# A change to a kernel

A Trainium2 kernel in raw Bass. Each change is traced through the code before it is run; then its result is given, and at the end why.

## The inputs

From the reference program:

~~~python
kernel_name = 'mk_xattn_ffn_d2_seqx_r4_4a0068'
~~~

The reference program's inputs, by name, type and shape:

~~~text
x: float32 [16, 256, 256]
ctx_1024: float32 [16, 256, 256]
mask_Bx1xSxS2_ik1: int32 [16, 1, 256, 256]
L0_xattn_W_out: float32 [256, 256]
L0_xattn_b_out: float32 [256]
L0_ffn_w1: float32 [1024, 256]
L0_ffn_b1: float32 [1024]
L0_ffn_w2: float32 [256, 1024]
L0_ffn_b2: float32 [256]
L1_xattn_Wq: float32 [256, 256]
L1_xattn_bq: float32 [256]
L1_xattn_Wk: float32 [256, 256]
L1_xattn_bk: float32 [256]
L1_xattn_Wv: float32 [256, 256]
L1_xattn_bv: float32 [256]
L1_xattn_Wo: float32 [256, 256]
L1_xattn_bo: float32 [256]
L1_ffn_Wfc_s: float32 [256, 1024]
L1_ffn_bfc_s: float32 [1024]
L1_ffn_Wproj_s: float32 [1024, 256]
L1_ffn_bproj_s: float32 [256]
L1_ffn_Wr: float32 [256, 8]
L1_ffn_Wfc: float32 [8, 256, 1024]
L1_ffn_bfc: float32 [8, 1024]
L1_ffn_Wproj: float32 [8, 1024, 256]
L1_ffn_bproj: float32 [8, 256]
~~~

## The kernel

This version passes the check below. Parts that the changes do not touch are left out, as marked.

~~~python
from contextlib import ExitStack
import concourse.bass as bass
from concourse import mybir
F32 = mybir.dt.float32
F16 = mybir.dt.float16
BF16 = mybir.dt.bfloat16
I32 = mybir.dt.int32
ALU = mybir.AluOpType
ACT = mybir.ActivationFunctionType
AX = mybir.AxisListType
P = 128
STAGE_FROM = 0
STAGE_TO = 9
def wait(eng, sem, value):
    if isinstance(value, int) and value <= 0:
        return
    eng.wait_ge(sem, value)
def wait_apart(eng, passed, sem, value):
    if isinstance(value, int):
        return wait(eng, sem, value)
    eng.wait_ge(sem, value)
    eng.sem_inc(passed, 1)
class Shape:
    def __init__(self, d):
        self.NB, self.S, self.D = d["x"].shape
        self.NQ = self.S // P
# ... lines 27 to 32 stand in the diff
                        ("rstd", [P, NT]), ("nmr", [P, NT])):
        m[name] = ctx.enter_context(nc.sbuf_tensor(name, shape, F32))
# ... lines 35 to 40 left out
def ln_vector(v, m, X, NT, D, number):
# ... lines 42 to 60 left out
    link(v.tensor_tensor(ln_a[:], ln_a[:], ln_b[:], ALU.mult))
# ... lines 62 to 68 stand in the diff
    SPLIT = 4 * DH
    UNITS = NQ * HP
    SCALE = 1.0 / D ** 0.5
    with ExitStack() as ctx:
        def sb(name, shape, dt=F32):
            return ctx.enter_context(nc.sbuf_tensor(name, shape, dt))
        def sem(name):
            return ctx.enter_context(nc.semaphore(name))
# ... lines 77 to 96 left out
        p_hi = [sb(f"p_hi{s}", [P, 2, NQ, P], F16) for s in range(4)]
        p_lo = [sb(f"p_lo{s}", [P, 2, NQ, P], F16) for s in range(4)]
# ... lines 99 to 104 stand in the diff
        s_mask = [sem(f"mask_in{s}") for s in range(2)]
# ... lines 106 to 130 left out
        s_oT = sem("oT_ready")
# ... lines 132 to 137 stand in the diff
        psum_fill = bank[6]
# ... lines 139 to 143 left out
        def at(b, u, lag):
# ... lines 145 to 149 left out
        def walk(eng, pre, tick):
            pre(0, 0)
            for b in range(2):
                for u in range(UNITS):
                    tick(b, u, b % 2)
            with eng.Fori(1, NB // 2 - 1) as i:
                for s in range(2):
                    for u in range(UNITS):
                        tick(2 * i + s, u, s)
            for b in range(NB - 2, NB):
                for u in range(UNITS):
                    tick(b, u, b % 2)
            for u in range(UNITS - 1):
                tick(NB, u, 0)
        @block.sync
        def _(sp):
            sp.dma_start(ident[:], d["ident"]).then_inc(s_const, 16)
# ... lines 167 to 170 left out
            sp.dma_start(bo_bc[:], d["L0_xattn_b_out"].rearrange("(a n) -> a n", a=1).to_broadcast([P, D])).then_inc(s_const, 16)
            def load(b, s):
                wait(sp, s_klo, b - 1)
# ... lines 174 to 184 stand in the diff
            pool.tensor_copy(ident16[:], ident[:]).then_inc(s_id16, 1)
# ... lines 186 to 188 left out
            def pre(b, s):
                b1 = b + 1
                pool.wait_ge(s_ctx[s], 8 * (b - s) + 16)
                wait_apart(pool, s_passed_p, s_PV, UNITS * (b - 1))
                pool.tensor_copy(k_split[s][:, :, :, 0, :], ctx_rows[s][:].rearrange("p t (h e) -> p t h e", h=H)).then_inc(s_khi, 1)
                pool.wait_ge(s_khi, b1)
# ... lines 195 to 200 left out
                wait_apart(pool, s_passed_p, s_fillT, 4 * (b - 1))
# ... lines 202 to 205 left out
                pool.wait_ge(s_qhi, b1)
                pool.tensor_tensor(q_split[s][:, :, :, 2, :], q_rows[s][:].rearrange("p t (h e) -> p t h e", h=H),
                                   q_split[s][:, :, :, 0, :], ALU.subtract).then_inc(s_qlo, 1)
                wait_apart(pool, s_passed_p, s_qlo, b1)
# ... lines 210 to 220 stand in the diff
            act.preload_act_table(ACT.Exp)
            def pre(b, s):
                pass
            def tick(b, u, s):
                w = at(b, u, 0)
                if w:
# ... lines 227 to 230 left out
                    for j in range(2):
                        h = 2 * (u % HP) + j
                        ins = act.activation(probs[p][:, j, :], scores[p][:, j, :], ACT.Exp, bias=neg_max[p][:, j:j + 1],
                                             scale=SCALE, accum_out=row_sum[u // HP][:, h:h + 1])
# ... lines 235 to 396 left out
def quant_mlp(nc, d, g, X, ident, banks):
    NT, D = g.NT, g.D
    FF = d["L0_ffn_w1"].shape[0]
    J = FF // P
    KC = D // P
    TPC = 4
    NC = NT // TPC
    CW = TPC * P
    with ExitStack() as ctx:
        def sb(name, shape, dt=F32):
            return ctx.enter_context(nc.sbuf_tensor(name, shape, dt))
        def sem(name):
            return ctx.enter_context(nc.semaphore(name))
        ln = g.ln
        xn = sb("xn", [P, NT, D])
# ... lines 412 to 414 left out
        w1 = sb("w1", [P, J, D])
        w2 = sb("w2", [P, KC, FF])
# ... lines 417 to 420 left out
        b1 = sb("b1", [P, J])
# ... lines 422 to 448 left out
        hf = [sb(f"hf{i}", [P, 2, CW]) for i in range(2)]
# ... lines 450 to 624 left out
        def _(v):
# ... lines 626 to 714 left out
            def output(c, i, first):
                v.wait_ge(m_y, c + 1)
                if not first:
                    v.wait_ge(m_xa, c - 1)
                v.tensor_tensor(y[i][:], banks[2][:].rearrange("p (t c) -> p t c", t=TPC),
                                scale2[:].rearrange("p (t c) -> p t c", t=1).to_broadcast([P, TPC, D]), ALU.mult).then_inc(m_ys, 1)
# ... lines 721 to 727 left out
            with v.Fori(2, NC // 2) as n:
                hidden(2 * n, 0, False)
                output(2 * n - 1, 1, False)
# ... lines 731 to 738 stand in the diff
    TOPK = 6
    BIG = 1e30
    with ExitStack() as ctx:
        def sb(name, shape, dt=F32):
            return ctx.enter_context(nc.sbuf_tensor(name, shape, dt))
        def sem(name):
            return ctx.enter_context(nc.semaphore(name))
# ... lines 746 to 780 left out
        first = sb("first", [NB, 1])
        top = sb("top", [NB, 1])
        total = sb("total", [NB, 1])
# ... lines 784 to 798 stand in the diff
# ... lines 799 to 827 left out
        def walk(eng, tick):
            for b in range(2):
                tick(b, b)
            with eng.Fori(1, NB // 2 - 1) as i:
                for s in range(2):
                    tick(2 * i + s, s)
            for b in range(NB - 2, NB + 1):
                tick(b, b % 2)
        def known(b):
            return isinstance(b, int)
        @block.sync
        def _(sp):
# ... lines 840 to 844 left out
            sp.dma_start(bo2_bc[:], d["L1_xattn_bo"].rearrange("(a n) -> a n", a=1).to_broadcast([P, D])).then_inc(c_w, 16)
# ... lines 846 to 851 left out
# ... lines 852 to 889 stand in the diff
            for q in range(4):
                for k in range(NQ):
                    n = NB // 4
                    src = bass.AP(tensor=lag_dram.tensor, offset=q * n * 2 * S + S - P - k * P, ap=[[1, P], [2 * S, n], [1, S]])
                    sp.dma_start(mixT[:, q * n:(q + 1) * n, k, :], src).then_inc(c_mx[q], 16)
# ... lines 895 to 897 left out
        def _(pool):
# ... lines 899 to 905 left out
            with pool.Fori(0, NT) as T:
# ... lines 907 to 917 stand in the diff
                if not (known(b) and b >= NB):
                    act.wait_ge(c_pr, b + 1)
                    wait(act, c_df, b - 1)
# ... lines 921 to 935 stand in the diff
        @block.tensor
        def _(pe):
# ... lines 938 to 1014 left out
        def _(v):
# ... lines 1016 to 1027 left out
            def copy_zf(b):
# ... lines 1029 to 1043 stand in the diff
                for t in range(NQ):
                    T = NQ * b + t
                    ins = v.tensor_scalar(xr[s][:, t, :], X[:, T, :], ln["rstd"][:, bass.ts(T, 1)], ln["nmr"][:, bass.ts(T, 1)],
                                          ALU.mult, ALU.add)
                ins.then_inc(c_xr, 1)
            def products(b, s):
                v.wait_ge(c_xf, b + 1)
                wait(v, c_sm, b - 1)
# ... lines 1052 to 1098 left out
            with v.Fori(0, NT // 4) as i:
                for q in range(4):
                    T = 4 * i + q
                    v.wait_ge(c_mo, T + 1)
                    v.tensor_tensor(X[:, T, :], X[:, T, :], banks[q][:, 0:D], ALU.add).then_inc(c_xa, 1)
def moe(nc, d, g, X, ident, banks, halves_dram):
    NB, S, D, NQ, NT = g.NB, g.S, g.D, g.NQ, g.NT
    NE, _, F = d["L1_ffn_Wfc"].shape
    KC, J = D // P, F // P
    SLOT = 256
    ST = SLOT // P
    PICKS = 2
    NSLOT = (PICKS * NT * P + NE * (SLOT - 1)) // SLOT
    MOST = NT * P // SLOT
# ... lines 1113 to 1118 stand in the diff
        def sem(name):
            return ctx.enter_context(nc.semaphore(name))
        slots_x = nc.dram_tensor("slots_x", [NSLOT * SLOT, D], F32).ap()
# ... lines 1122 to 1128 stand in the diff
        ones = sb("moe_ones", [P, P])
# ... lines 1130 to 1132 left out
        lT = [sb(f"lT{i}", [NE, 4 * P]) for i in range(2)]
# ... lines 1134 to 1138 left out
        base = sb("moe_base", [P, NT, NE])
        peak = [sb(f"moe_peak{i}", [P, NT]) for i in range(PICKS)]
        pick = sb("moe_pick", [P, NT])
        gate = [sb(f"gate{i}", [P, NT]) for i in range(PICKS)]
# ... lines 1143 to 1146 left out
        start = sb("start", [P, NE + 1])
# ... lines 1148 to 1173 stand in the diff
        e_p = sem("prefix_in_psum")
# ... lines 1175 to 1193 stand in the diff
        block = ctx.enter_context(nc.Block())
        def walk(eng, tick):
            for s in range(2):
                tick(s, s)
            with eng.Fori(1, NSLOT // 2) as i:
                for p in range(2):
                    tick(2 * i + p, p)
            for s in range(2 * (NSLOT // 2), NSLOT + 1):
                tick(s, s % 2)
# ... lines 1203 to 1208 stand in the diff
            sp.dma_start(before[:], d["before"]).then_inc(e_c, 16)
# ... lines 1210 to 1256 stand in the diff
            pool.wait_ge(e_set, 1)
            pool.memset(ones[:], 1.0).then_inc(e_set, 1)
            pool.wait_ge(e_pos, PICKS)
            pool.wait_ge(e_zero, 16)
            for T in range(NT):
# ... lines 1262 to 1267 stand in the diff
                for q in range(PICKS):
# ... lines 1269 to 1336 stand in the diff
            for c in range(NT // TPC):
# ... lines 1338 to 1434 stand in the diff
                ins.then_inc(e_v, 1)
# ... lines 1436 to 1441 left out
            v.wait_ge(e_lt, NT // TPC)
# ... lines 1443 to 1462 left out
            while step < NT:
# ... lines 1464 to 1466 left out
                src, step, n = dst, 2 * step, n + 1
# ... lines 1468 to 1474 left out
            v.tensor_scalar(slot_e[:], slot_ef[:], 1.0, None, ALU.subtract).then_inc(e_slot, 1)
            link(v.tensor_tensor(base[:], src[:], total[:], ALU.subtract))
            link(v.tensor_tensor(base[:].rearrange("p t e -> p (t e)"), base[:].rearrange("p t e -> p (t e)"), banks[2][:, 0:NT * NE], ALU.add))
            link(v.scalar_tensor_tensor(base[:], over(start[:, 0:NE], full, 1), float(SLOT), base[:], ALU.mult, ALU.add))
            for q in range(PICKS):
# ... lines 1480 to 1511 stand in the diff
    with ExitStack() as ctx:
# ... lines 1513 to 1515 left out
        X = ctx.enter_context(nc.sbuf_tensor("X", [P, g.NT, g.D], F32))
        ident = ctx.enter_context(nc.sbuf_tensor("ident", [P, P], F32))
        banks = [ctx.enter_context(nc.psum_tensor(f"banks{i}", [P, 1024], F32)) for i in range(4)]
# ... lines 1519 to 1527 stand in the diff
    with ExitStack() as ctx:
        s_out = ctx.enter_context(nc.semaphore("out_stored"))
        block = ctx.enter_context(nc.Block())
        @block.sync
        def _(sp):
            sp.dma_start(out.rearrange("b (t p) c -> p (b t) c", p=P), X[:]).then_inc(s_out, 16)
            sp.wait_ge(s_out, 16)
# ... lines 1535 to 1546 left out
    scale = 1.0 / (S * D)
# ... lines 1548 to 1561 left out
    SLOT = 256
# ... lines 1563 to 1586 left out
    NE, D, F = arrays["L1_ffn_Wfc"].shape
# ... lines 1588 to 1591 left out
    shape = arrays["x"].shape
# ... lines 1593 to 1596 left out
~~~

## The check

Each version is built for the chip and then run in the instruction-level simulator with its race detector on. The run must end, and the outputs must be finite and agree with the reference within bounds. A version can fail by a data race, a semaphore race, a deadlock, NaN or inf, wrong values, a read of memory that it has not written, or a refusal by the build. The simulator fills memory that was never written with NaN and refuses most reads of bytes that still belong to an earlier tile. The race detector takes semaphore waits and drains, with what follows from them, as order. Queue order serves between TensorE's matmuls and transposes, except in the row-tile case below; on another engine it does not order a compute instruction's write after an earlier compute instruction's read, whatever the distance. It also counts as data races, when nothing orders them, two engines on one PSUM bank and 32-partition quadrant, reads included; two matmuls from different row tiles of one tiling mode into one bank and quadrant; and two Pool instructions in which different Q7 cores both read or both write the same 16 partitions, the cores being counted from each operand's start partition. A wait on an engine's compute instruction covers its earlier compute instructions. Most reads of SBUF or PSUM bytes last written under another tensor's name are refused, padding included.

## Change 1, to the kernel above

~~~diff
--- before.py
+++ after.py
@@ -27,6 +27,7 @@
         self.NT = self.NB * self.NQ
 EPS = 1e-5
 LN_STEPS = 12
+WSCALE = 256.0
 def ln_memory(ctx, nc, NT):
     m = {}
     for name, shape in (("stats", [P, NT, 6]), ("ln_a", [P, NT]), ("ln_b", [P, NT]), ("ln_std", [P, NT]),
@@ -62,7 +63,7 @@
     link(v.tensor_scalar(ln_a[:], ln_a[:], -0.5, 1.5, ALU.mult, ALU.add))
     link(v.tensor_tensor(rstd[:], rstd[:], ln_a[:], ALU.mult))
     link(v.scalar_tensor_tensor(nmr[:], nmr[:], -0.5, rstd[:], ALU.mult, ALU.mult))
-def attention(nc, d, g, X, ident, banks):
+def attention(nc, d, g, X, ident, banks, halves_dram):
     NB, S, D, NQ, NT = g.NB, g.S, g.D, g.NQ, g.NT
     H, DH = 16, 16
     HP = H // 2
@@ -99,6 +100,10 @@
         o_sum = sb("o_sum", [P, H, DH])
         o_rows = [sb(f"o_rows{s}", [P, D]) for s in range(2)]
         oT = sb("oT", [P, 2, P])
+        NE, _, F = d["L1_ffn_Wfc"].shape
+        HALF = D * F // P
+        w_in = [sb(f"w_in{s}", [P, HALF]) for s in range(2)]
+        w_cut = [sb(f"w_cut{s}", [P, 2, HALF], F16) for s in range(2)]
         s_const = sem("const_in")
         s_x = sem("x_in")
         s_ctx = [sem(f"ctx_in{s}") for s in range(2)]
@@ -132,6 +137,9 @@
         s_op = sem("projected")
         s_xadd = sem("x_added")
         s_passed_v, s_passed_p = g.passed_vector, g.passed_pool
+        s_wi = [sem(f"moe_half_in{s}") for s in range(2)]
+        s_wc = sem("moe_half_cut")
+        s_ws = [sem(f"moe_half_stored{s}") for s in range(2)]
         psum_s = bank[0:2]
         psum_t = bank[2:4]
         psum_o = bank[4:6]
@@ -174,11 +182,35 @@
                 sp.dma_start(ctx_rows[s][:], ctx_view[:, b, :, :]).then_inc(s_ctx[s], 16)
                 wait(sp, s_mb, b - 1)
                 sp.dma_start(mask_int[s][:], mask_view[:, b, :, :]).then_inc(s_mask[s], 16)
+            def load_half(e, s):
+                wait(sp, s_wc, 3 * (2 * e + s - 1))
+                if isinstance(e, int) and e == NE:
+                    src = (d["L1_ffn_Wfc_s"].rearrange("(k p) f -> p k f", p=P) if s == 0 else
+                           d["L1_ffn_Wproj_s"].rearrange("(j p) c -> p j c", p=P))
+                else:
+                    src = (d["L1_ffn_Wfc"][bass.ds(e, 1)].rearrange("o (k p) f -> p (o k) f", p=P) if s == 0 else
+                           d["L1_ffn_Wproj"][bass.ds(e, 1)].rearrange("o (j p) c -> p (o j) c", p=P))
+                sp.dma_start(w_in[s][:].rearrange("p (k f) -> p k f", k=src.shape[1]), src).then_inc(s_wi[s], 16)
+            def store_half(e, s):
+                sp.wait_ge(s_wc, 3 * (2 * e + s + 1))
+                sp.dma_start(halves_dram[bass.ds(2 * e + s, 1)].rearrange("o p n -> p (o n)"),
+                             w_cut[s][:].rearrange("p a n -> p (a n)")).then_inc(s_ws[s], 16)
             for b in range(2):
                 load(b, b)
+                load_half(0, b)
             with sp.Fori(1, NB // 2) as i:
                 for s in range(2):
                     load(2 * i + s, s)
+                    load_half(i, s)
+                    store_half(i - 1, s)
+            for e in range(NB // 2, NE + 1):
+                for s in range(2):
+                    load_half(e, s)
+                    store_half(e - 1, s)
+            for s in range(2):
+                store_half(NE, s)
+            for s in range(2):
+                sp.wait_ge(s_ws[s], 16 * (NE + 1))
         @block.gpsimd
         def _(pool):
             pool.wait_ge(s_const, 48)
@@ -210,11 +242,23 @@
                 for t in range(NQ):
                     ins = pool.tensor_copy(q_split[s][:, t, :, 1:4:2, :], q_split[s][:, t, :, 0:3:2, :])
                 ins.then_inc(s_qdup, 1)
+            def cut(n, s):
+                wait_apart(pool, s_passed_p, s_wi[s], 8 * (n - s) + 16)
+                wait_apart(pool, s_passed_p, s_ws[s], 8 * (n - s))
+                pool.tensor_scalar(w_in[s][:], w_in[s][:], WSCALE, None, ALU.mult).then_inc(s_wc, 1)
+                wait_apart(pool, s_passed_p, s_wc, 3 * n + 1)
+                pool.tensor_copy(w_cut[s][:, 0, :], w_in[s][:]).then_inc(s_wc, 1)
+                pool.wait_ge(s_wc, 3 * n + 2)
+                pool.tensor_tensor(w_cut[s][:, 1, :], w_in[s][:], w_cut[s][:, 0, :], ALU.subtract).then_inc(s_wc, 1)
             for b in range(2):
                 pre(b, b)
+                cut(b, b)
             with pool.Fori(1, NB // 2) as i:
                 for s in range(2):
                     pre(2 * i + s, s)
+                    cut(2 * i + s, s)
+            for n in range(NB, 2 * (NE + 1)):
+                cut(n, n % 2)
         @block.scalar
         def _(act):
             ln_scalar(act, ln, NT, 0)
@@ -731,8 +775,7 @@
                 hidden(2 * n + 1, 1, False)
                 output(2 * n, 0, False)
             output(NC - 1, 1, False)
-WSCALE = 256.0
-def autocorrelation(nc, d, g, X, ident, banks, halves_dram):
+def autocorrelation(nc, d, g, X, ident, banks):
     NB, S, D, NQ, NT = g.NB, g.S, g.D, g.NQ, g.NT
     KC = D // P
     DZ = D + 1
@@ -784,15 +827,6 @@
         lag_w = sb("lag_w", [NB, 2, S])
         lag_e = sb("lag_e", [NB, S])
         mixT = sb("mixT", [P, NB, NQ, S])
-        NE, _, F = d["L1_ffn_Wfc"].shape
-        HALF = KC * F
-        place = mixT[:].rearrange("p b q s -> p (b q s)")
-        w_in = [place[:, s * HALF:(s + 1) * HALF] for s in range(2)]
-        w_cut = [place[:, (2 + s) * HALF:(3 + s) * HALF].bitcast(F16).rearrange("p (a n) -> p a n", a=2) for s in range(2)]
-        c_wi = [sem(f"moe_weights_in{s}") for s in range(2)]
-        c_wh = sem("weights_high")
-        c_wl = sem("weights_low")
-        c_wst = [sem(f"weights_stored{s}") for s in range(2)]
         lag_dram = nc.dram_tensor("lag_weights", [NB, 2 * S], F32).ap()
         c_w = sem("c_weights_in")
         c_ctx = [sem(f"c_ctx_in{s}") for s in range(2)]
@@ -852,38 +886,11 @@
             def load(b, s):
                 wait(sp, c_tr, b - 1)
                 sp.dma_start(ctx_in[s][:], rows[:, b, :, :]).then_inc(c_ctx[s], 16)
-            def load_weights(i, s):
-                wait(sp, c_wl, 2 * i + s - 1)
-                if known(i) and i == NE:
-                    src = (d["L1_ffn_Wfc_s"].rearrange("(k p) f -> p k f", p=P) if s == 0 else
-                           d["L1_ffn_Wproj_s"].rearrange("(j p) c -> p j c", p=P))
-                else:
-                    src = (d["L1_ffn_Wfc"][bass.ds(i, 1)].rearrange("o (k p) f -> p (o k) f", p=P) if s == 0 else
-                           d["L1_ffn_Wproj"][bass.ds(i, 1)].rearrange("o (j p) c -> p (o j) c", p=P))
-                sp.dma_start(w_in[s].rearrange("p (k f) -> p k f", k=src.shape[1]), src).then_inc(c_wi[s], 16)
-            def store_weights(i, s):
-                sp.wait_ge(c_wl, 2 * i + s + 1)
-                sp.dma_start(halves_dram[bass.ds(2 * i + s, 1)].rearrange("o p n -> p (o n)"),
-                             w_cut[s].rearrange("p a n -> p (a n)")).then_inc(c_wst[s], 16)
-            for s in range(2):
-                load(s, s)
-                load_weights(0, s)
-            for s in range(2):
-                load(2 + s, s)
-                load_weights(1, s)
-                store_weights(0, s)
-            with sp.Fori(2, NB // 2) as i:
+            for b in range(2):
+                load(b, b)
+            with sp.Fori(1, NB // 2) as i:
                 for s in range(2):
                     load(2 * i + s, s)
-                    load_weights(i, s)
-                    store_weights(i - 1, s)
-            for s in range(2):
-                load_weights(NE, s)
-                store_weights(NE - 1, s)
-            for s in range(2):
-                store_weights(NE, s)
-            for s in range(2):
-                sp.wait_ge(c_wst[s], 16 * (NE + 1))
             sp.wait_ge(c_lw, 2)
             sp.dma_start(lag_dram, lag_w[:].rearrange("b a s -> b (a s)")).then_inc(c_ls, 16)
             sp.wait_ge(c_ls, 16)
@@ -907,11 +914,6 @@
                 pool.tensor_tensor(X[:, T, :], X[:, T, :], bias_bc[:], ALU.add).then_inc(c_xb, 1)
         @block.scalar
         def _(act):
-            def high(n, s):
-                act.wait_ge(c_wi[s], 8 * (n - s) + 16)
-                if not (known(n) and n < 2):
-                    act.wait_ge(c_wst[s], 8 * (n - s))
-                act.activation(w_cut[s][:, 0, :], w_in[s], ACT.Copy, scale=WSCALE).then_inc(c_wh, 1)
             def tick(b, s):
                 if not (known(b) and b + 1 >= NB):
                     columns(b + 1, 1 - s)
@@ -921,15 +923,12 @@
                     act.activation(z[s][:], banks[1][:].rearrange("p (t c) -> p t c", t=NQ)[:, :, 0:DZ], ACT.Copy).then_inc(c_z, 1)
                     act.activation(vp[:, bass.ts(b, NQ), :], banks[2][:].rearrange("p (t c) -> p t c", t=NQ)[:, :, 0:D],
                                    ACT.Copy).then_inc(c_vp, 1)
-                    high(b, s)
             def columns(b, s):
                 act.wait_ge(c_tr, b + 1)
                 wait(act, c_pr, b - 1)
                 act.activation(ctxT[s][:].rearrange("p k t -> p (k t)"), banks[0][:, s * 512:(s + 1) * 512], ACT.Copy).then_inc(c_cT, 1)
             columns(0, 0)
             walk(act, tick)
-            for s in range(2):
-                high(2 * NE + s, s)
             ln_scalar(act, ln, NT, 2)
             act.wait_ge(c_tp, 1)
             act.activation(lag_e[:], work[:], ACT.Exp, bias=top[:, 0:1], scale=1.0, accum_out=total[:]).then_inc(c_ex, 1)
@@ -1029,15 +1028,8 @@
                 v.wait_ge(c_df, b + 1)
                 v.tensor_tensor(zf[:, b, :, :], banks[3][:].rearrange("p (t c) -> p t c", t=NQ)[:, :, 0:DZ], zf_bias[:], ALU.add)\
                  .then_inc(c_zf, 1)
-            def low(n, s):
-                v.wait_ge(c_wh, n + 1)
-                v.scalar_tensor_tensor(w_cut[s][:, 1, :], w_in[s], WSCALE, w_cut[s][:, 0, :], ALU.mult, ALU.subtract).then_inc(c_wl, 1)
-            with v.Fori(0, NB // 2) as i:
-                for s in range(2):
-                    copy_zf(2 * i + s)
-                    low(2 * i + s, s)
-            for s in range(2):
-                low(2 * NE + s, s)
+            with v.Fori(0, NB) as b:
+                copy_zf(b)
             ln_vector(v, ln, X, NT, D, 2)
             def normalised(b, s):
                 wait(v, c_xf, b - 1)
@@ -1113,6 +1105,8 @@
     TPC = 4
     CHUNKS = NT // ST
     RING = 8
+    EARLY = CHUNKS // 2
+    LATE = CHUNKS - EARLY
     with ExitStack() as ctx:
         def sb(name, shape, dt=F32):
             return ctx.enter_context(nc.sbuf_tensor(name, shape, dt))
@@ -1122,7 +1116,8 @@
         slots_y = nc.dram_tensor("slots_y", [NSLOT * SLOT, D], F32).ap()
         ln = g.ln
         xn = sb("moe_xn", [P, NT, D])
-        xnT = sb("moe_xnT", [P, KC, NT * P])
+        xT32 = [sb(f"moe_xT32_{i}", [P, KC, 4 * P]) for i in range(2)]
+        xnT = sb("moe_xnT", [P, 2, KC, NT * P], F16)
         zeros = sb("zeros", [P, D])
         wr = sb("wr", [P, KC, NE])
         before = sb("before", [P, P])
@@ -1148,26 +1143,28 @@
         cmp_s = sb("cmp_s", [P, NSLOT, NE])
         slot_ef = sb("slot_ef", [P, NSLOT])
         slot_e = sb("slot_e", [P, NSLOT], I32)
-        w1 = [sb(f"moe_w1_{i}", [P, KC, F]) for i in range(2)]
-        w2 = [sb(f"moe_w2_{i}", [P, J, D]) for i in range(2)]
+        w1 = [sb(f"moe_w1_{i}", [P, 2, KC, F], F16) for i in range(2)]
+        w2 = [sb(f"moe_w2_{i}", [P, 2, J, D], F16) for i in range(2)]
         b1 = [sb(f"moe_b1_{i}", [P, J]) for i in range(2)]
         b2 = [sb(f"moe_b2_{i}", [P, D]) for i in range(2)]
         rows = [sb(f"moe_rows{i}", [P, ST, D]) for i in range(2)]
-        rT = [sb(f"moe_rT{i}", [P, KC, SLOT]) for i in range(2)]
-        hT = [sb(f"moe_hT{i}", [P, J, SLOT]) for i in range(2)]
+        rT = [sb(f"moe_rT{i}", [P, 2, KC, SLOT], F16) for i in range(2)]
+        hf = [sb(f"moe_hf{i}", [P, J, SLOT]) for i in range(2)]
+        hT = [sb(f"moe_hT{i}", [P, 2, J, SLOT], F16) for i in range(2)]
         y = [sb(f"moe_y{i}", [P, ST, D]) for i in range(2)]
-        ring = [sb(f"moe_ring{i}", [P, D]) for i in range(RING)]
+        ring = [xn[:, i, :] for i in range(RING)]
         e_c = sem("moe_constants_in")
         e_set = sem("moe_constants_set")
         e_zero = sem("slots_zeroed")
         e_v = sem("moe_vector_step")
         e_xn = sem("moe_xn_ready")
         e_t = sem("moe_xn_transposed")
-        e_tc = sem("moe_xnT_copied")
+        e_tc = sem("moe_xT32_copied")
+        e_xh = sem("moe_xnT_high")
+        e_xl = sem("moe_xnT_low")
         e_l = sem("logits_in_psum")
         e_lc = sem("logits_copied")
         e_lt = sem("logits_transposed")
-        e_lr = sem("logits_ready")
         e_d = sem("gate_difference")
         e_e = sem("gate_exp_ready")
         e_m = sem("picks_ready")
@@ -1175,19 +1172,19 @@
         e_pos = sem("positions_ready")
         e_slot = sem("slot_experts_ready")
         e_sc = sem("rows_scattered")
-        e_w = [sem(f"moe_weights_in{i}") for i in range(2)]
+        e_w1 = [sem(f"moe_w1_in{i}") for i in range(2)]
+        e_w2 = [sem(f"moe_w2_in{i}") for i in range(2)]
         e_r = [sem(f"moe_rows_in{i}") for i in range(2)]
         e_rt = sem("rows_transposed")
-        e_rc = sem("rows_copied")
+        e_rh = sem("rT_high")
+        e_rl = sem("rT_low")
         e_f = sem("moe_hidden_in_psum")
         e_g = sem("moe_gelu_done")
+        e_hh = sem("moe_hidden_high")
+        e_hl = sem("moe_hidden_low")
         e_o = sem("moe_output_in_psum")
-        e_y = sem("moe_y_ready")
+        e_y = sem("moe_output_taken")
         e_st = [sem(f"moe_y_stored{i}") for i in range(2)]
-        e_f2 = sem("shared_hidden_in_psum")
-        e_g2 = sem("shared_gelu_done")
-        e_o2 = sem("shared_output_in_psum")
-        e_y2 = sem("shared_added")
         e_ga = [sem(f"rows_gathered{i}") for i in range(RING)]
         e_ad = sem("gathered_added")
         e_b = sem("shared_bias_added")
@@ -1203,6 +1200,10 @@
         def known(s):
             return isinstance(s, int)
         SHARED = NSLOT % 2
+        assert SHARED == 1 and EARLY % 2 == 0 and LATE % 2 == 0
+        def weights_loaded(s, p):
+            return 32 * (1 + p) + 16 * (s - p)
+        OUT = [banks[2][:, p * 512:(p + 1) * 512] for p in range(2)]
         @block.sync
         def _(sp):
             sp.dma_start(wr[:], d["L1_ffn_Wr"].rearrange("(k p) e -> p k e", p=P)).then_inc(e_c, 16)
@@ -1210,47 +1211,67 @@
             sp.dma_start(e_rank[:], d["e_rank"]).then_inc(e_c, 16)
             sp.dma_start(e_table[:], d["e_table"]).then_inc(e_c, 16)
             sp.dma_start(s_table[:], d["s_table"]).then_inc(e_c, 16)
+            def shared1():
+                sp.dma_start(w1[SHARED][:].rearrange("p a k f -> p (a k f)"), halves_dram[2 * NE]).then_inc(e_w1[SHARED], 16)
+                sp.dma_start(b1[SHARED][:], d["moe_b1s"]).then_inc(e_w1[SHARED], 16)
+            def shared2():
+                sp.dma_start(w2[SHARED][:].rearrange("p a j c -> p (a j c)"), halves_dram[2 * NE + 1]).then_inc(e_w2[SHARED], 16)
+                sp.dma_start(b2[SHARED][:], d["L1_ffn_bproj_s"].rearrange("(a n) -> a n", a=1).to_broadcast([P, D])).then_inc(e_w2[SHARED], 16)
+            shared1()
+            shared2()
             sp.wait_ge(e_set, 1)
             n = NSLOT * SLOT // P
             sp.dma_start(slots_x.rearrange("(p n) c -> p n c", p=P), zeros[:].rearrange("p (n c) -> p n c", n=1).to_broadcast([P, n, D]))\
               .then_inc(e_zero, 16)
-            def weights(s, p):
-                wait(sp, e_y, s - 1)
-                sp.wait_ge(e_slot, 1)
-                e = sp.value_load(slot_e[0:1, bass.ts(s, 1)], min_val=0, max_val=NE - 1)
-                sp.dma_start(w1[p][:], d["L1_ffn_Wfc"][bass.ds(e, 1)].rearrange("o (k p) f -> p (o k) f", p=P)).then_inc(e_w[p], 16)
-                sp.dma_start(w2[p][:], d["L1_ffn_Wproj"][bass.ds(e, 1)].rearrange("o (j p) c -> p (o j) c", p=P)).then_inc(e_w[p], 16)
-                sp.dma_start(b1[p][:], d["moe_b1"][bass.ds(e, 1)].rearrange("o p j -> p (o j)")).then_inc(e_w[p], 16)
-                sp.dma_start(b2[p][:], d["L1_ffn_bproj"][bass.ds(e, 1)].to_broadcast([P, D])).then_inc(e_w[p], 16)
+            def expert(s):
+                return sp.value_load(slot_e[0:1, bass.ts(s, 1)], min_val=0, max_val=NE - 1)
+            def first_weights(s, p):
+                e = expert(s)
+                wait(sp, e_g, 4 * (EARLY + s - 1) if not (known(s) and s == 0) else 0)
+                sp.dma_start(w1[p][:].rearrange("p a k f -> p (a k f)"), halves_dram[bass.ds(2 * e, 1)].rearrange("o p n -> p (o n)")).then_inc(e_w1[p], 16)
+                sp.dma_start(b1[p][:], d["moe_b1"][bass.ds(e, 1)].rearrange("o p j -> p (o j)")).then_inc(e_w1[p], 16)
+            def second_weights(s, p):
+                e = expert(s)
+                wait(sp, e_y, EARLY + s - 1 if not (known(s) and s == 0) else 0)
+                sp.dma_start(w2[p][:].rearrange("p a j c -> p (a j c)"), halves_dram[bass.ds(2 * e + 1, 1)].rearrange("o p n -> p (o n)")).then_inc(e_w2[p], 16)
+                sp.dma_start(b2[p][:], d["L1_ffn_bproj"][bass.ds(e, 1)].to_broadcast([P, D])).then_inc(e_w2[p], 16)
             def slot_rows(s, p):
                 wait(sp, e_rt, s - 1)
                 sp.dma_start(rows[p][:], slots_x[bass.ts(s, SLOT), :].rearrange("(t p) c -> p t c", p=P)).then_inc(e_r[p], 16)
             def store(s, p):
-                sp.wait_ge(e_y, s + 1)
+                sp.wait_ge(e_y, EARLY + s + 1)
                 sp.dma_start(slots_y[bass.ts(s, SLOT), :].rearrange("(t p) c -> p t c", p=P), y[p][:]).then_inc(e_st[p], 16)
-            weights(0, 0)
-            weights(1, 1)
+            sp.wait_ge(e_slot, 1)
+            first_weights(0, 0)
+            second_weights(0, 0)
             sp.wait_ge(e_sc, 16 * PICKS * NT)
             slot_rows(0, 0)
             slot_rows(1, 1)
+            sp.wait_ge(e_g, 4 * EARLY)
+            first_weights(1, 1)
+            sp.wait_ge(e_b, EARLY)
+            second_weights(1, 1)
             def tick(s, p):
                 if not (known(s) and s + 2 >= NSLOT):
                     slot_rows(s + 2, p)
-                    weights(s + 2, p)
-                store(s, p)
+                    first_weights(s + 2, p)
+                if known(s) and s + 2 == NSLOT:
+                    sp.wait_ge(e_g, 4 * (EARLY + NSLOT - 1))
+                    shared1()
+                if not (known(s) and s < 1):
+                    store(s - 1, 1 - p)
+                    if not (known(s) and s + 1 >= NSLOT):
+                        second_weights(s + 1, 1 - p)
+                    if known(s) and s + 1 == NSLOT:
+                        sp.wait_ge(e_y, EARLY + NSLOT - 1)
+                        shared2()
             for s in range(2):
                 tick(s, s)
             with sp.Fori(1, NSLOT // 2 - 1) as i:
                 for p in range(2):
                     tick(2 * i + p, p)
-            for s in range(2 * (NSLOT // 2 - 1), NSLOT):
+            for s in range(2 * (NSLOT // 2 - 1), NSLOT + 1):
                 tick(s, s % 2)
-                if s == NSLOT - 2:
-                    wait(sp, e_y, NSLOT - 1)
-                    sp.dma_start(w1[SHARED][:], d["L1_ffn_Wfc_s"].rearrange("(k p) f -> p k f", p=P)).then_inc(e_w[SHARED], 16)
-                    sp.dma_start(w2[SHARED][:], d["L1_ffn_Wproj_s"].rearrange("(j p) c -> p j c", p=P)).then_inc(e_w[SHARED], 16)
-                    sp.dma_start(b1[SHARED][:], d["moe_b1s"]).then_inc(e_w[SHARED], 16)
-                    sp.dma_start(b2[SHARED][:], d["L1_ffn_bproj_s"].rearrange("(a n) -> a n", a=1).to_broadcast([P, D])).then_inc(e_w[SHARED], 16)
         @block.gpsimd
         def _(pool):
             pool.memset(zeros[:], 0.0).then_inc(e_set, 1)
@@ -1262,6 +1283,7 @@
                 for q in range(PICKS):
                     pool.indirect_dma_start(out=slots_x, out_offset=bass.IndirectOffsetOnAxis(ap=pos[q][:, T:T + 1], axis=0),
                                             in_=xn[:, T, :], in_offset=None).then_inc(e_sc, 16)
+            pool.wait_ge(e_sc, 16 * PICKS * NT)
             for p in range(2):
                 pool.wait_ge(e_st[p], 16 * ((NSLOT + 1 - p) // 2))
             for T in range(NT):
@@ -1269,68 +1291,78 @@
                     n = PICKS * T + q
                     if n >= RING:
                         pool.wait_ge(e_ad, n - RING + 1)
-                    pool.indirect_dma_start(out=ring[n % RING][:], out_offset=None, in_=slots_y,
+                    pool.indirect_dma_start(out=ring[n % RING], out_offset=None, in_=slots_y,
                                             in_offset=bass.IndirectOffsetOnAxis(ap=pos[q][:, T:T + 1], axis=0))\
                         .then_inc(e_ga[n % RING], 16)
+        def copy_logits(act, c):
+            act.wait_ge(e_l, c + 1)
+            if c >= 2:
+                act.wait_ge(e_lt, c - 1)
+            act.activation(lT[c % 2][:], banks[2][0:NE, (c % 2) * 512:(c % 2) * 512 + 512], ACT.Copy).then_inc(e_lc, 1)
         @block.scalar
         def _(act):
             ln_scalar(act, ln, NT, 3)
             act.preload_act_table(ACT.Copy)
             for c in range(NT // TPC):
                 act.wait_ge(e_t, c + 1)
-                act.activation(xnT[:, :, c * TPC * P:(c + 1) * TPC * P], banks[c % 2][:].rearrange("p (k t) -> p k t", k=KC), ACT.Copy).then_inc(e_tc, 1)
-            for c in range(NT // TPC):
-                act.wait_ge(e_l, c + 1)
                 if c >= 2:
-                    act.wait_ge(e_lt, c - 1)
-                act.activation(lT[c % 2][:], banks[2][0:NE, (c % 2) * 512:(c % 2) * 512 + 512], ACT.Copy).then_inc(e_lc, 1)
+                    act.wait_ge(e_l, c - 1)
+                src = banks[c % 2][:].rearrange("p (k t) -> p k t", k=KC)
+                act.activation(xT32[c % 2][:], src, ACT.Copy).then_inc(e_tc, 1)
+                act.activation(xnT[:, 0, :, c * TPC * P:(c + 1) * TPC * P], src, ACT.Copy).then_inc(e_xh, 1)
+                if c >= 1:
+                    copy_logits(act, c - 1)
+            copy_logits(act, NT // TPC - 1)
             act.wait_ge(e_d, 1)
             act.activation(gate[1][:], peak[1][:], ACT.Exp).then_inc(e_e, 1)
             act.preload_act_table(ACT.Gelu_apprx_tanh)
             def copy_rows(s, p):
                 act.wait_ge(e_rt, s + 1)
-                wait(act, e_f, 4 * (s - 1))
-                act.activation(rT[p][:].rearrange("p k t -> p (k t)"), banks[3][:, 512:1024], ACT.Copy).then_inc(e_rc, 1)
-            def gelu(s, p):
+                if not (known(s) and s < 2):
+                    act.wait_ge(e_f, 4 * (EARLY + s - 1))
+                act.activation(rT[p][:, 0, :, :].rearrange("p k t -> p (k t)"), banks[3][:, 512:1024], ACT.Copy).then_inc(e_rh, 1)
+            def gelu(n, p, buffer):
                 for jp in range(J // 2):
-                    act.wait_ge(e_f, 4 * s + jp + 1)
+                    act.wait_ge(e_f, 4 * n + jp + 1)
                     if jp == 0:
-                        wait(act, e_o, s - 1)
+                        wait(act, e_hl, 4 * (n - 1))
                     for q in range(2):
                         j = 2 * jp + q
                         src = banks[jp // 2][:, (jp % 2) * 512 + q * SLOT:(jp % 2) * 512 + (q + 1) * SLOT]
-                        ins = act.activation(hT[p][:, j, :], src, ACT.Gelu_apprx_tanh, bias=b1[p][:, j:j + 1])
+                        ins = act.activation(hf[p][:, j, :], src, ACT.Gelu_apprx_tanh, bias=b1[buffer][:, j:j + 1], scale=1.0 / WSCALE)
                     ins.then_inc(e_g, 1)
+            def shared_gelus(base, count):
+                for c in range(2):
+                    gelu(base + c, (base + c) % 2, SHARED)
+                with act.Fori(1, count // 2) as i:
+                    for p in range(2):
+                        gelu(base + 2 * i + p, (base + p) % 2, SHARED)
             def tick(s, p):
                 if not (known(s) and s + 1 >= NSLOT):
                     copy_rows(s + 1, 1 - p)
                 if not (known(s) and s >= NSLOT):
-                    gelu(s, p)
+                    gelu(EARLY + s, p, p)
+            act.wait_ge(e_w1[SHARED], 32)
+            shared_gelus(0, EARLY)
             copy_rows(0, 0)
             walk(act, tick)
-            def shared_gelu(c, p):
-                for jp in range(J // 2):
-                    act.wait_ge(e_f2, 4 * c + jp + 1)
-                    if jp == 0:
-                        wait(act, e_o2, c - 1)
-                    for q in range(2):
-                        j = 2 * jp + q
-                        src = banks[jp // 2][:, (jp % 2) * 512 + q * SLOT:(jp % 2) * 512 + (q + 1) * SLOT]
-                        ins = act.activation(hT[p][:, j, :], src, ACT.Gelu_apprx_tanh, bias=b1[SHARED][:, j:j + 1])
-                    ins.then_inc(e_g2, 1)
-            act.wait_ge(e_w[SHARED], 64 * ((NSLOT + 1 - SHARED) // 2) + 64)
-            act.wait_ge(e_o, NSLOT)
-            for c in range(2):
-                shared_gelu(c, c)
-            with act.Fori(1, CHUNKS // 2) as i:
-                for p in range(2):
-                    shared_gelu(2 * i + p, p)
+            act.wait_ge(e_w1[SHARED], weights_loaded(NSLOT, SHARED))
+            shared_gelus(EARLY + NSLOT, LATE)
+        def chunk_logits(pe, c):
+            pe.wait_ge(e_tc, c + 1)
+            if c >= 2:
+                pe.wait_ge(e_lc, c - 1)
+            for k in range(KC):
+                ins = pe.matmul(banks[2][0:NE, (c % 2) * 512:(c % 2) * 512 + 512], wr[:, k, :], xT32[c % 2][:, k, :],
+                                start=(k == 0), stop=(k == KC - 1))
+            ins.then_inc(e_l, 1)
         def turn(pe, c):
             pe.wait_ge(e_lc, c + 1)
             for t in range(TPC):
                 T = TPC * c + t
                 ins = pe.transpose(banks[3][:, T * NE:(T + 1) * NE], lT[c % 2][:, t * P:(t + 1) * P], ident[0:NE, 0:NE])
             ins.then_inc(e_lt, 1)
+        PARTS = ((0, 0), (0, 1), (1, 0))
         @block.tensor
         def _(pe):
             pe.wait_ge(e_c, 16 * 5)
@@ -1338,97 +1370,95 @@
                 pe.wait_ge(e_xn, TPC * (c + 1))
                 if c >= 2:
                     pe.wait_ge(e_tc, c - 1)
+                    pe.wait_ge(e_xh, c - 1)
+                    pe.wait_ge(e_xl, c - 1)
                 for k in range(KC):
                     for t in range(TPC):
                         ins = pe.transpose(banks[c % 2][:, k * 512 + t * P:k * 512 + (t + 1) * P], xn[:, TPC * c + t, k * P:(k + 1) * P], ident[:])
                 ins.then_inc(e_t, 1)
-            for c in range(NT // TPC):
-                pe.wait_ge(e_tc, c + 1)
-                if c >= 2:
-                    pe.wait_ge(e_lc, c - 1)
-                for k in range(KC):
-                    ins = pe.matmul(banks[2][0:NE, (c % 2) * 512:(c % 2) * 512 + 512], wr[:, k, :], xnT[:, k, c * 512:(c + 1) * 512],
-                                    start=(k == 0), stop=(k == KC - 1))
-                ins.then_inc(e_l, 1)
                 if c:
-                    turn(pe, c - 1)
+                    chunk_logits(pe, c - 1)
+                if c > 1:
+                    turn(pe, c - 2)
+            chunk_logits(pe, NT // TPC - 1)
+            turn(pe, NT // TPC - 2)
             turn(pe, NT // TPC - 1)
             pe.wait_ge(e_m, 1)
             pe.wait_ge(e_set, 2)
             pe.matmul(banks[2][:, 0:NT * NE], before[:], tmp[:].rearrange("p t e -> p (t e)"), start=True, stop=True)
             pe.matmul(banks[2][:, 512:512 + NT * NE], ones[:], tmp[:].rearrange("p t e -> p (t e)"), start=True, stop=True).then_inc(e_p, 1)
             pe.wait_ge(e_pos, PICKS)
+            pe.wait_ge(e_xh, NT // TPC)
+            pe.wait_ge(e_xl, NT // TPC)
             def rows_T(s, p):
                 pe.wait_ge(e_r[p], 8 * (s - p) + 16)
-                wait(pe, e_rc, s)
+                wait(pe, e_rl, s)
                 for k in range(KC):
                     for t in range(ST):
                         ins = pe.transpose(banks[3][:, 512 + (k * ST + t) * P:512 + (k * ST + t + 1) * P], rows[p][:, t, k * P:(k + 1) * P], ident[:])
                 ins.then_inc(e_rt, 1)
-            def first(s, p):
-                pe.wait_ge(e_w[p], 32 * (s - p) + 64)
-                pe.wait_ge(e_rc, s + 1)
+            def first(n, buffer, moving):
                 for jp in range(J // 2):
-                    wait(pe, e_g, 4 * (s - 1) + jp + 1)
+                    wait(pe, e_g, 4 * (n - 1) + jp + 1)
                     for q in range(2):
                         j = 2 * jp + q
                         at = (jp % 2) * 512 + q * SLOT
                         for k in range(KC):
-                            ins = pe.matmul(banks[jp // 2][:, at:at + SLOT], w1[p][:, k, j * P:(j + 1) * P], rT[p][:, k, :],
-                                            start=(k == 0), stop=(k == KC - 1))
+                            for w, x in PARTS:
+                                ins = pe.matmul(banks[jp // 2][:, at:at + SLOT], w1[buffer][:, w, k, j * P:(j + 1) * P], moving(x, k),
+                                                start=(k == 0 and (w, x) == PARTS[0]), stop=(k == KC - 1 and (w, x) == PARTS[-1]))
                     ins.then_inc(e_f, 1)
-            def second(s, p):
-                pe.wait_ge(e_g, 4 * s + 4)
-                wait(pe, e_y, s)
+            def second(n, p, buffer):
+                pe.wait_ge(e_hl, 4 * n + 4)
+                wait(pe, e_y, n - 1)
                 for t in range(ST):
                     for j in range(J):
-                        ins = pe.matmul(banks[3][:, t * D:(t + 1) * D], hT[p][:, j, t * P:(t + 1) * P], w2[p][:, j, :],
-                                        start=(j == 0), stop=(j == J - 1))
+                        for w, x in PARTS:
+                            ins = pe.matmul(OUT[p][:, t * D:(t + 1) * D], hT[p][:, x, j, t * P:(t + 1) * P], w2[buffer][:, w, j, :],
+                                            start=(j == 0 and (w, x) == PARTS[0]), stop=(j == J - 1 and (w, x) == PARTS[-1]))
                 ins.then_inc(e_o, 1)
+            def shared_chunks(base, chunk0, count):
+                def one(c):
+                    first(base + c, SHARED, lambda x, k: xnT[:, x, k, bass.ts(c + chunk0, SLOT)])
+                q = base % 2
+                one(0)
+                one(1)
+                second(base, q, SHARED)
+                with pe.Fori(1, count // 2) as i:
+                    one(2 * i)
+                    second(base + 2 * i - 1, 1 - q, SHARED)
+                    one(2 * i + 1)
+                    second(base + 2 * i, q, SHARED)
+                second(base + count - 1, 1 - q, SHARED)
+            pe.wait_ge(e_w1[SHARED], 32)
+            pe.wait_ge(e_w2[SHARED], 32)
+            shared_chunks(0, 0, EARLY)
             def tick(s, p):
                 if not (known(s) and s + 1 >= NSLOT):
                     rows_T(s + 1, 1 - p)
                 if not (known(s) and s >= NSLOT):
-                    first(s, p)
+                    pe.wait_ge(e_w1[p], weights_loaded(s, p))
+                    pe.wait_ge(e_rl, s + 1)
+                    first(EARLY + s, p, lambda x, k: rT[p][:, x, k, :])
                 if not (known(s) and s < 1):
-                    second(s - 1, 1 - p)
+                    pe.wait_ge(e_w2[1 - p], weights_loaded(s - 1, 1 - p))
+                    second(EARLY + s - 1, 1 - p, 1 - p)
             rows_T(0, 0)
             walk(pe, tick)
-            def shared_first(c, p):
-                for jp in range(J // 2):
-                    wait(pe, e_g2, 4 * (c - 1) + jp + 1)
-                    for q in range(2):
-                        j = 2 * jp + q
-                        at = (jp % 2) * 512 + q * SLOT
-                        for k in range(KC):
-                            ins = pe.matmul(banks[jp // 2][:, at:at + SLOT], w1[SHARED][:, k, j * P:(j + 1) * P],
-                                            xnT[:, k, bass.ts(c, SLOT)], start=(k == 0), stop=(k == KC - 1))
-                    ins.then_inc(e_f2, 1)
-            def shared_second(c, p):
-                pe.wait_ge(e_g2, 4 * c + 4)
-                wait(pe, e_y2, c)
-                for t in range(ST):
-                    for j in range(J):
-                        ins = pe.matmul(banks[3][:, t * D:(t + 1) * D], hT[p][:, j, t * P:(t + 1) * P], w2[SHARED][:, j, :],
-                                        start=(j == 0), stop=(j == J - 1))
-                ins.then_inc(e_o2, 1)
-            pe.wait_ge(e_w[SHARED], 64 * ((NSLOT + 1 - SHARED) // 2) + 64)
-            pe.wait_ge(e_y, NSLOT)
-            shared_first(0, 0)
-            shared_first(1, 1)
-            shared_second(0, 0)
-            with pe.Fori(1, CHUNKS // 2) as i:
-                shared_first(2 * i, 0)
-                shared_second(2 * i - 1, 1)
-                shared_first(2 * i + 1, 1)
-                shared_second(2 * i, 0)
-            shared_second(CHUNKS - 1, 1)
+            pe.wait_ge(e_w1[SHARED], weights_loaded(NSLOT, SHARED))
+            pe.wait_ge(e_w2[SHARED], weights_loaded(NSLOT, SHARED))
+            shared_chunks(EARLY + NSLOT, EARLY, LATE)
         @block.vector
         def _(v):
             ln_vector(v, ln, X, NT, D, 3)
             with v.Fori(0, NT) as T:
                 v.tensor_scalar(xn[:, T, :], X[:, T, :], ln["rstd"][:, bass.ts(T, 1)], ln["nmr"][:, bass.ts(T, 1)],
                                 ALU.mult, ALU.add).then_inc(e_xn, 1)
+            for c in range(NT // TPC):
+                at = slice(c * TPC * P, (c + 1) * TPC * P)
+                v.wait_ge(e_xh, c + 1)
+                v.tensor_tensor(xnT[:, 1, :, at], banks[c % 2][:].rearrange("p (k t) -> p k t", k=KC), xnT[:, 0, :, at], ALU.subtract)\
+                 .then_inc(e_xl, 1)
             done = 0
             def link(ins):
                 nonlocal done
@@ -1480,32 +1510,66 @@
                 link(v.tensor_tensor(hot[q][:], hot[q][:], base[:], ALU.mult))
                 link(v.tensor_reduce(posf[q][:], hot[q][:], AX.X, ALU.add))
                 v.tensor_copy(pos[q][:], posf[q][:]).then_inc(e_pos, 1)
+            def low_rows(s, p):
+                v.wait_ge(e_rh, s + 1)
+                v.tensor_tensor(rT[p][:, 1, :, :].rearrange("p k t -> p (k t)"), banks[3][:, 512:1024],
+                                rT[p][:, 0, :, :].rearrange("p k t -> p (k t)"), ALU.subtract).then_inc(e_rl, 1)
+            def cut(n, p):
+                for jp in range(J // 2):
+                    at = slice(2 * jp, 2 * jp + 2)
+                    v.wait_ge(e_g, 4 * n + jp + 1)
+                    if jp == 0:
+                        wait(v, e_o, n - 1)
+                    v.tensor_copy(hT[p][:, 0, at, :], hf[p][:, at, :]).then_inc(e_hh, 1)
+                    v.wait_ge(e_hh, 4 * n + jp + 1)
+                    v.tensor_tensor(hT[p][:, 1, at, :], hf[p][:, at, :], hT[p][:, 0, at, :], ALU.subtract).then_inc(e_hl, 1)
             def output(s, p):
-                v.wait_ge(e_o, s + 1)
+                v.wait_ge(e_o, EARLY + s + 1)
                 if not (known(s) and s < 2):
                     v.wait_ge(e_st[p], 8 * (s - p))
-                v.wait_ge(e_w[p], 32 * (s - p) + 64)
-                v.tensor_tensor(y[p][:], banks[3][:, 0:ST * D].rearrange("p (t c) -> p t c", t=ST),
-                                b2[p][:].rearrange("p c -> p () c").to_broadcast([P, ST, D]), ALU.add).then_inc(e_y, 1)
-            for s in range(2):
-                output(s, s)
-            with v.Fori(1, NSLOT // 2) as i:
-                for p in range(2):
-                    output(2 * i + p, p)
-            output(NSLOT - 1, (NSLOT - 1) % 2)
-            v.wait_ge(e_w[SHARED], 64 * ((NSLOT + 1 - SHARED) // 2) + 64)
-            for c in range(CHUNKS):
-                v.wait_ge(e_o2, c + 1)
-                at = slice(ST * c, ST * (c + 1))
-                v.tensor_tensor(X[:, at, :], X[:, at, :], banks[3][:, 0:ST * D].rearrange("p (t c) -> p t c", t=ST), ALU.add).then_inc(e_y2, 1)
-                v.wait_ge(e_y2, c + 1)
+                v.wait_ge(e_w2[p], weights_loaded(s, p))
+                v.scalar_tensor_tensor(y[p][:], OUT[p].rearrange("p (t c) -> p t c", t=ST), 1.0 / WSCALE,
+                                       b2[p][:].rearrange("p c -> p () c").to_broadcast([P, ST, D]), ALU.mult, ALU.add).then_inc(e_y, 1)
+            def shared_output(n, p, chunk):
+                at = bass.ts(chunk, ST)
+                v.wait_ge(e_o, n + 1)
+                v.scalar_tensor_tensor(X[:, at, :], OUT[p].rearrange("p (t c) -> p t c", t=ST), 1.0 / WSCALE, X[:, at, :], ALU.mult, ALU.add)\
+                 .then_inc(e_y, 1)
+                v.wait_ge(e_y, n + 1)
                 v.tensor_tensor(X[:, at, :], X[:, at, :], b2[SHARED][:].rearrange("p c -> p () c").to_broadcast([P, ST, D]), ALU.add).then_inc(e_b, 1)
-                v.wait_ge(e_b, c + 1)
-                for T in range(ST * c, ST * (c + 1)):
+            v.wait_ge(e_w2[SHARED], 32)
+            cut(0, 0)
+            cut(1, 1)
+            shared_output(0, 0, 0)
+            with v.Fori(1, EARLY // 2) as i:
+                cut(2 * i, 0)
+                shared_output(2 * i - 1, 1, 2 * i - 1)
+                cut(2 * i + 1, 1)
+                shared_output(2 * i, 0, 2 * i)
+            shared_output(EARLY - 1, 1, EARLY - 1)
+            v.wait_ge(e_b, EARLY)
+            def tick(s, p):
+                if not (known(s) and s + 1 >= NSLOT):
+                    low_rows(s + 1, 1 - p)
+                if not (known(s) and s >= NSLOT):
+                    cut(EARLY + s, p)
+                if not (known(s) and s < 1):
+                    output(s - 1, 1 - p)
+            low_rows(0, 0)
+            walk(v, tick)
+            v.wait_ge(e_w2[SHARED], weights_loaded(NSLOT, SHARED))
+            late = EARLY + NSLOT
+            cut(late, late % 2)
+            for c in range(LATE):
+                if c + 1 < LATE:
+                    cut(late + c + 1, (late + c + 1) % 2)
+                shared_output(late + c, (late + c) % 2, EARLY + c)
+                v.wait_ge(e_b, EARLY + c + 1)
+                for T in range(NT * c // LATE, NT * (c + 1) // LATE):
                     for q in range(PICKS):
                         n = PICKS * T + q
                         v.wait_ge(e_ga[n % RING], 16 * (n // RING + 1))
-                        v.scalar_tensor_tensor(X[:, T, :], ring[n % RING][:], gate[q][:, T:T + 1], X[:, T, :], ALU.mult, ALU.add).then_inc(e_ad, 1)
+                        v.scalar_tensor_tensor(X[:, T, :], ring[n % RING], gate[q][:, T:T + 1], X[:, T, :], ALU.mult, ALU.add).then_inc(e_ad, 1)
                         v.wait_ge(e_ad, n + 1)
 def program(nc, d, out):
     g = Shape(d)
@@ -1519,9 +1583,9 @@
         NE, _, F = d["L1_ffn_Wfc"].shape
         halves_dram = nc.dram_tensor("moe_halves", [2 * (NE + 1), P, 2 * g.D * F // P], F16).ap()
         if STAGE_FROM == 0:
-            attention(nc, d, g, X, ident, banks)
+            attention(nc, d, g, X, ident, banks, halves_dram)
             quant_mlp(nc, d, g, X, ident, banks)
-            autocorrelation(nc, d, g, X, ident, banks, halves_dram)
+            autocorrelation(nc, d, g, X, ident, banks)
             moe(nc, d, g, X, ident, banks, halves_dram)
         store(nc, out, g, X)
 def store(nc, out, g, X):
~~~

### Trace

1. Hunks in diff order.
- `WSCALE` moves up. `attention` takes `halves_dram` and gains `w_in`, `w_cut`, `s_wi`, `s_wc`, `s_ws`.
- SP gains `load_half`/`store_half`; Pool gains `cut`.
- `autocorrelation` loses the same work: the views on `mixT`, `c_wi`, `c_wh`, `c_wl`, `c_wst`, `high`, `low`. `copy_zf` is now looped over `b`.
- `moe`: F16 halves for `xnT`, `w1`, `w2`, `rT`, `hT`; new `xT32`, `hf`. `ring` becomes rows of `xn`. Weight semaphores are split into `e_w1`/`e_w2`. Outputs go to the two banks of `banks[2]` (`OUT`). Shared chunks run EARLY before and LATE after the slots.

2. Sizes. `H, DH = 16, 16` gives D=256. `banks[0][:, s * 512:...]` as "k t" with KC=2 gives S=256, NQ=2. Four gelu counts per chunk give J=8, F=1024, HALF=2048. The old loop over NB//2 pairs followed by `NE` gives NE=NB/2. The old views need 4*2048 <= 512*NB, and NT*NE=NB*NB must fit 512 columns, so NB=16, NE=8, NT=32. NSLOT=10232//256=39, CHUNKS=16, EARLY=LATE=8. The new assertion holds (39 odd, 8 even).

3. Attention halves. Can `load_half` overwrite a half being cut? It waits `3 * (n - 1)`: for n=2 that is 3, all of cut(0); for n=16, 45, cuts 0 to 14. Cut n waits `8 * (n - s) + 16` loads (16, 32 at n=2, 144 at n=16) and `8 * (n - s)` stores (16 at n=2, 128 at n=16). The three Pool steps carry waits 3n+1 and 3n+2 between them, so the in-place multiply, high copy and subtraction are ordered by completion, as the Trainium skill's GPSIMD page requires where Pool cores could differ. All operands start at partition 0. Store n waits 3(n+1).

4. Could SP and Pool block each other? For i=1, s=0, SP issues load(2), load_half(1,0) (s_wc>=3), then store_half(0,0) (s_wc>=3); Pool reached 3 in cut(0,0), before the loop. Cut(2) needs that store, already issued. The tail is e=8 only: load the shared half, store 7, then store 8; Pool cuts 16 and 17. The final wait is 16*9 per buffer. Eighteen DRAM entries are all written before SP leaves, and SP itself later issues their reads. Closed.

5. Autocorrelation. Does a removed wait carry other ordering? `high` and `low` ordered only `w_in`/`w_cut`, views of `mixT`. `mixT` is now first written by its own DMA. `copy_zf` keeps `c_df >= b + 1` and its increment, for b=0 to 15. SP loads cover 0, 1, then 2 to 15. Closed.

6. Moe space. Growth is `hf` 16 KiB plus `xT32` 8 KiB minus ring 8 KiB, 16 KiB net. The large tensors: X 32, xn 32, xT32 8, xnT 32, weights 32, rows 4, rT 4, hf 16, hT 16, y 4, b2 2, zeros 1, lT 4 = 187 KiB. Small tables are partly left out; those visible are about 1 KiB each. Under about 208 KiB this appears to fit, though the exact total cannot be formed. The same holds for 32 KiB more in attention, where many allocations are left out.

7. Transposes and logits. PE at c writes `banks[c%2]` after `e_tc`, `e_xh`, `e_xl` >= c-1, so both ACT reads and the Vector read of c-2 are over. Do ACT and Vector read one bank together? Vector waits `e_xh >= c + 1`, after both ACT reads of it; ACT's next chunk is in the other tensor. `xT32[c%2]` is rewritten after `e_l >= c - 1`, logits c-2. `lT` rewrite for c waits `e_lt >= c - 1`, turn c-2.

8. Cycle here? PE at c=2: transposes(2), logits(1) on `e_tc>=2`, turn(0) on `e_lc>=1`. ACT at c=1 copies logits(0), which PE made in its c=1 pass. At c=7 PE's turn(5) needs `e_lc>=6`, ACT's c=6 pass, which needs logits(5) from PE's c=6. After the loop come logits(7), turn(6), turn(7), and ACT ends with copy 7. No cycle.

9. Early shared chunks. PE waits `e_pos`, `e_xh`, `e_xl`, so `banks[0..2]` are free. first(0) and gelu(0) skip nonpositive waits. first(1), jp waits `e_g >= jp+1`. gelu(2) waits `e_hl >= 4`, cut(0). cut(2) waits `e_o >= 1`, second(0). second(2) waits `e_hl >= 12`, `e_y >= 1`. Vector's order cut 0, cut 1, output 0, cut 2, output 1 matches PE's one 0, one 1, second 0, one 2, second 1. Every group in a PSUM bank finishes before the next `start`, so the Trainium skill's rule on PSUM accumulation (a start clears the whole bank's bits) harms nothing.

10. Weight counts. `weights_loaded`: slot 0 is 32, slot 1 is 64 (shared 32 plus own 32), slot 2 is 64, slot 3 is 96, late shared 64+16*38=672. Increments on buffer 1: 32 + 19*32 + 32 = 672. Each wait needs everything issued so far. For slot 3, `first_weights` waits e_g>=40, after gelu 9, whose PE producer had waited 64. ACT reads `b1` after `e_f`, behind that PE wait.

11. SP ticks. Tick 0: rows(2), first(2) on e_g>=36. Tick 1: rows(3), first(3) on 40, store(0) on e_y>=9, second(2) on e_y>=9. Generally `w2` for slot s+1 is issued at tick s and used in PE tick s+2; `w1` for s+2 at tick s likewise. Tick 37 waits e_g 184 (n up to 45, slot 37) before shared1. Tick 38 waits e_y 46 before shared2. Tick 39 stores slot 38. The loop covers 2 to 35, the tail 36 to 39.

12. Slot pipeline. PE rows_T(s+1) waits `e_rl >= s+1`; Vector made that in low_rows(s). Vector reads `banks[3]` after ACT's `e_rh`. `rT` rewrite waits `e_f >= 4*(EARLY+s-1)`, first of slot s-2; Vector's half follows through `e_rh`. `OUT[p]` reuse waits e_y>=n-1, outputs to n-2. `y[p]` waits `8 * (s - p)`. EARLY is even, so n and s share parity. Each engine's tick s needs only earlier SP ticks: no ring found.

13. Late shared: base 47, q=1. PE second(47) uses OUT[1], Vector `late % 2`=1, ACT `(base + c) % 2`=1. All agree. Chunks 8 to 15 cover X rows 16 to 31. Gather rows at c are 4c to 4c+3; rows finished reach 17+2c (c=6: 27<=29; c=7: 31<=31), and rows under 16 closed by `e_b >= EARLY`.

14. Ring in `xn`: do gathers overwrite `xn` under a scatter or a transpose? Pool waits `e_sc` 1024, then all stores (20*16 and 19*16), which follow PE. The name stays `moe_xn`. Slot reuse waits `e_ad`. The DMA writes SBUF, not PSUM.

15. Values. Weights are scaled by 256; gelu uses `scale=1.0 / WSCALE` with an unscaled bias; outputs multiply by 1/256 before the bias. Three of four half products remain, and the dropped low*low is tiny. Routing logits still use fp32 `xT32`. Layouts (a, k f) and (a, j c) match between store and load; index 2e+s matches 2e and 2e+1.

16. Weighing. No fault followed. The riskiest new access is the shared weights' reload of `w1[1]`/`w2[1]` around the slots, closed by `sp.wait_ge(e_b, EARLY)` and `sp.wait_ge(e_g, 4 * (EARLY + NSLOT - 1))`. What remains is space in lines left out and the extra register loads on SP. The forecast is a pass.

Verdict before the run: it passes the check (chance of passing: 82 in 100).

### Result

The version passed the check.

## Why change 1 passed

A near version failed with a data race:

~~~text
RaceCondition: Single-core race (core 0)
WRITE(moe_b2_1) without proper synchronization with prior op READ(moe_b2_1) which is DVE instruction #2559, but this WRITE is only synchronized with DVE instructions through #2558. The current op is SDMA packets on HWDGE queue of SP (qSPDynamicHW) engines 0,1,2,3,4,5,6,7,8,9,10,11,12,13,14,15 (#136 on engine 0).
Prior Instruction I-9866 : DVE TensorTensor wait:S[moe_output_taken]>=8 out=[dt.float32@X_set+3584:[[8192, 128], [1, 512]]] in=[dt.float32@X_set+3584:[[8192, 128], [1, 512]], dt.float32@moe_b2_1_set:[[256, 128], [0, 2], [1, 256]]] op=AluOpType.add  update:S[shared_bias_added]++1
[cut]
~~~

From that version to this one:

~~~diff
--- before.py
+++ after.py
@@ -1227,11 +1227,11 @@
                 return sp.value_load(slot_e[0:1, bass.ts(s, 1)], min_val=0, max_val=NE - 1)
             def first_weights(s, p):
+                e = expert(s)
                 wait(sp, e_g, 4 * (EARLY + s - 1) if not (known(s) and s == 0) else 0)
-                e = expert(s)
                 sp.dma_start(w1[p][:].rearrange("p a k f -> p (a k f)"), halves_dram[bass.ds(2 * e, 1)].rearrange("o p n -> p (o n)")).then_inc(e_w1[p], 16)
                 sp.dma_start(b1[p][:], d["moe_b1"][bass.ds(e, 1)].rearrange("o p j -> p (o j)")).then_inc(e_w1[p], 16)
             def second_weights(s, p):
+                e = expert(s)
                 wait(sp, e_y, EARLY + s - 1 if not (known(s) and s == 0) else 0)
-                e = expert(s)
                 sp.dma_start(w2[p][:].rearrange("p a j c -> p (a j c)"), halves_dram[bass.ds(2 * e + 1, 1)].rearrange("o p n -> p (o n)")).then_inc(e_w2[p], 16)
                 sp.dma_start(b2[p][:], d["L1_ffn_bproj"][bass.ds(e, 1)].to_broadcast([P, D])).then_inc(e_w2[p], 16)
@@ -1250,5 +1250,5 @@
             sp.wait_ge(e_g, 4 * EARLY)
             first_weights(1, 1)
-            sp.wait_ge(e_y, EARLY)
+            sp.wait_ge(e_b, EARLY)
             second_weights(1, 1)
             def tick(s, p):
~~~

The weak spot is the handover of buffer 1 from the early shared chunks to slot 1. `shared_output` reads PSUM and increments `e_y`. It then waits `v.wait_ge(e_y, n + 1)` and adds `b2[SHARED]` in a second Vector instruction, which increments `e_b`. `e_y` at 8 therefore says nothing about the last bias add. `second_weights(1, 1)` overwrites `b2[1]` by DMA, and its own wait is only `e_y` >= EARLY + 0 = 8. The line `sp.wait_ge(e_b, EARLY)` in front of it supplies the missing order.

In the near version that line was `sp.wait_ge(e_y, EARLY)`. Its message names a write of `moe_b2_1` from SP's queue against the read by DVE instruction #2559 (I-9866). That instruction waits `moe_output_taken` >= 8, adds into X at offset 3584 (rows 14 and 15, chunk 7), and increments `shared_bias_added`. SP was ordered only through #2558, which is consistent with the instruction carrying the eighth `e_y`. The move of `e = expert(s)` ahead of the waits changes no wait value and has no part in this.

The deciding rule comes from the code and the message: a wait on an engine's compute instruction covers the instruction that increments and that engine's earlier compute instructions, not the next reader.

Later slots read `b2[p]` in the same instruction that increments `e_y`, so `e_y` is enough there.

On a chip. No chip run of this version is shown, and a pass in the simulator leaves that open.

The trace in hindsight. The forecast was right. Step 16 decided it and quoted the right line, but for the wrong bytes. It named "the shared weights' reload of `w1[1]`/`w2[1]`"; before the slots the load is slot 1's, and `e_b` guards `b2[1]`. `w2[1]` is already covered by `e_y` >= 8. No step examined the bias read after `e_y`.

Step 2's "NB=16" was partly a guess: its bounds also admit 20. The message supports 16, with a row of 8192 elements and a wait of 8. Step 6's "about 1 KiB each" is false: `start` takes 36 bytes and each `gate` 128. Its space verdict rested on left-out lines, and the pass settles it for both stages.

To carry over. When a buffer is reloaded after a phase whose last reader is a second instruction with its own semaphore, check that the DMA waits for that reader's count, and check each buffer loaded under the wait (here the bias as well as the weights).
